# A change to a kernel

A Trainium2 kernel in raw Bass. Each change is traced through the code before it is run; then its result is given, and at the end why.

## The inputs

From the reference program:

~~~python
kernel_name = 'mk_gps_d1_gnn_r8_0aa927'
~~~

The reference program's inputs, by name, type and shape:

~~~text
x: float32 [6250, 256]
src: int32 [200000]
dst: int32 [200000]
L0_gnn_W: float32 [256, 256]
L0_gnn_attn_fc: float32 [4, 128]
L0_gnn_ln_gamma: float32 [256]
L0_gnn_ln_beta: float32 [256]
L0_gnn_ffn_w: float32 [256, 256]
L0_gnn_ffn_b: float32 [256]
L0_mix_Wqkv: float32 [768, 256]
L0_mix_bqkv: float32 [768]
L0_mix_Wproj: float32 [256, 256]
L0_mix_bproj: float32 [256]
L0_mix_temperature: float32 [1, 8, 1, 1]
L0_ffn_gamma: float32 [256]
L0_ffn_beta: float32 [256]
L0_ffn_Wr: float32 [256, 8]
L0_ffn_br: float32 [8]
L0_ffn_W1: float32 [8, 256, 512]
L0_ffn_b1: float32 [8, 512]
L0_ffn_W2: float32 [8, 512, 256]
L0_ffn_b2: float32 [8, 256]
~~~

## The kernel

This version passes the check below. Parts that the changes do not touch are left out, as marked.

~~~python
import math
from contextlib import ExitStack
import numpy as np
import concourse.bass as bass
from concourse import mybir
F32 = mybir.dt.float32
I32 = mybir.dt.int32
BF16 = mybir.dt.bfloat16
ALU = mybir.AluOpType
ACT = mybir.ActivationFunctionType
AX = mybir.AxisListType
P = 128
N = 6250
C = 256
# ... lines 15 to 17 left out
LAST = N - (NT - 1) * P
GH, GD = 4, 64
TW = C + GH
# ... lines 21 to 29 left out
XE, HID = 8, 512
GT = 7
# ... lines 32 to 44 left out
GE = U * P
NGR = -(-E // GE)
STEPS = -(-(NGR + NT - 1) // 4) * 4
LAPS = STEPS // 4
AGT = STEPS - NGR + 1
PLAN = 512
# ... lines 51 to 61 stand in the diff
LN_EPS = 1e-5
SCALE = float(MD) ** 0.25
WIDTH1 = C + 2 * GH
S1_LOADS = 8 + 2 * GH
S4_LOADS = 9
NORMS = 2 * MH + 1
ROOT = math.sqrt(C)
# ... lines 69 to 85 left out
    def __init__(self, engine, sem, idle=None):
        self.engine, self.sem, self.idle, self.count = engine, sem, idle, 0
    def mark(self, instruction):
        instruction.then_inc(self.sem, 1)
        self.count = self.count + 1
# ... lines 91 to 94 left out
    def then(self, instruction, alone=True):
        self.mark(instruction)
        self.settle(alone)
# ... lines 98 to 103 left out
def _build(nc, t, ctx):
    def sb(name, shape, dt=F32):
        return ctx.enter_context(nc.sbuf_tensor(name, shape, dt))
    def sem(name):
        return ctx.enter_context(nc.semaphore(name))
    def over(ap, pattern, offset=0):
        return bass.AP(ap.tensor, ap.offset + offset, [list(ap.ap[0])] + [list(x) for x in pattern])
    table = nc.dram_tensor("table", [NP, TW], F32).ap()
    q_dram = nc.dram_tensor("q_dram", [NP, MH * XD], F32).ap()
    kv_dram = nc.dram_tensor("kv_dram", [NP, PAIRS, KVW], F32).ap()
# ... lines 114 to 120 stand in the diff
    agg = sb("agg", [P, AGT, TW])
    sd_tab = sb("sd_tab", [P, NT, 2 * GH])
    row_tab = sb("row_tab", [P, NT, 2 * GH])
    planes = sb("planes", [P, AGT * 4 * GH])
    row_pl = planes[:, :].bitcast(BF16).rearrange("p (a b n) -> p a b n", a=AGT, b=4)
# ... lines 126 to 131 left out
    away = sb("away", [P, 2, GE], BF16)
# ... lines 133 to 150 left out
    used = [0]
    def carve(*shape, at=None):
        size = int(np.prod(shape))
        start = used[0] if at is None else at
        if at is None:
            used[0] += size
        assert start + size <= ROOM, (start, size)
        v = room[:, start:start + size]
        if len(shape) == 2:
            v = v.rearrange("p (a b) -> p a b", a=shape[0])
        elif len(shape) == 3:
            v = v.rearrange("p (a b c) -> p a b c", a=shape[0], b=shape[1])
        elif len(shape) == 4:
            v = v.rearrange("p (a b c d) -> p a b c d", a=shape[0], b=shape[1], c=shape[2])
        return v
# ... lines 166 to 190 left out
    assert used[0] <= PLAN_AT, used[0]
    used[0] = PLAN_AT
# ... lines 193 to 199 left out
    stage1_end = used[0]
    words = plan[0:1, 0, :].bitcast(I32)
    used[0] = 0
# ... lines 203 to 220 left out
    stage3_end = used[0]
    used[0] = 0
# ... lines 223 to 236 left out
    few = carve(8, XE)
    sums = carve(2, BMAX)
    jacc = carve(2, max(BTILES))
    zidx = carve(len(BATCHES), XE)
    seg_end = carve(XE)
    seg_at = carve(XE)
    jrow = carve(max(BTILES))
# ... lines 244 to 247 left out
    places = carve(2, NT)
    tile_e = carve(TILES)
    tile_r = carve(TILES)
# ... lines 251 to 262 stand in the diff
    stage4_end = used[0]
    assert stage3_end <= stage4_end
    steps_a = col_step[:, :, :].rearrange("p a u -> p (a u)").bitcast(F32)
# ... lines 266 to 269 left out
    b2 = spare[:, :].rearrange("p (e n) -> p e n", e=XE)
    w2 = carve(XE, 4, C)
# ... lines 272 to 281 left out
    zeros = zero_t
    pbank = [ctx.enter_context(nc.psum_tensor(f"bank{i}", [P, 512], F32)) for i in range(8)]
# ... lines 284 to 386 left out
    mask_ready = sem("mask_ready")
    rank_made = sem("rank_made")
    routed = sem("routed")
    listed = sem("listed")
    placed = sem("placed")
# ... lines 392 to 398 stand in the diff
    h_done = sem("h_done")
    ye_made = sem("ye_made")
    ye_done = sem("ye_done")
# ... lines 402 to 404 left out
    out_done = [sem(f"out_done{i}") for i in range(4)]
    kv_parts = sem("kv_parts")
    KL = -(-NT // 4)
# ... lines 408 to 416 stand in the diff
            todo = [(BOFF[b] + at + skew[part], part < 6, g, part) for g, at in zip(range(*BATCHES[b + 1]), begins) for part in skew]
# ... lines 418 to 424 stand in the diff
        for i in range(GT * (last - first)):
            due_rows[BOFF[b] + BTILES[b] + 2 + i].append(GT * first + i)
    batch_of = [b for b, n in enumerate(BTILES) for _ in range(n)]
    tiles_of = [b for b, (first, last) in enumerate(BATCHES) for _ in range(GT * (last - first))]
    def turn(g, ph):
        return 2 * g + ph if g >= BATCHES[0][1] else BATCHES[0][1] * ph + g
    def ff_bank(g, j):
        return pbank[2 if j % 2 == 0 else 3 if g < BATCHES[0][1] else 0]
    def own(g, pair):
        return pair[g if g < BATCHES[0][1] else 0]
# ... lines 435 to 439 left out
    def _(sp):
# ... lines 441 to 443 left out
        def store_tile(a):
            rows = bass.ds(a.n * P, P)
            sp.wait_ge(proj_copied, a.n + 1)
            sp.dma_start(table[rows, :], whs[:, a.slot, :]).then_inc(st_out[a.slot], 16)
            sp.wait_ge(qkn_done, a.n + 1)
            sp.dma_start(q_dram[rows, :], qs[:, a.slot, :]).then_inc(st_out[a.slot], 16)
            sp.dma_start(kv_dram[rows, :, :], kvs[:, a.slot, :, :]).then_inc(st_out[a.slot], 16)
# ... lines 451 to 460 left out
        def load_row(k):
            if k.after(4):
                sp.wait_ge(rows_taken, k.n - 3)
            sp.dma_start(rows_b[:, k.slot, :], rows_dram[bass.ds(k.n, 1), :].rearrange("a n -> (a n)").partition_broadcast(P)).then_inc(row_in[k.slot], 16)
# ... lines 465 to 473 left out
        def load_k(pair, j, s):
# ... lines 475 to 479 left out
            sp.dma_start(unit_in[:, s, :], kv_dram[bass.ds((4 * j + s) * P, P), pair, :]).then_inc(unit_loaded[s], 16)
        def load_q(q, s):
# ... lines 482 to 485 left out
            sp.dma_start(unit_in[:, s, 0:2 * XD], q_dram[bass.ds(q * P, P), s * 2 * XD:(s + 1) * 2 * XD]).then_inc(unit_loaded[s], 16)
        def store_mix(q):
            sp.wait_ge(mix_copied, q + 1)
            sp.dma_start(mix_dram[bass.ds(q * P, P), :], mixo[:, :]).then_inc(mix_stored, 16)
# ... lines 490 to 494 left out
        early += [(w2[:, e, :, :], t["W2"][e].rearrange("(c p) n -> p c n", p=P), s_w4e) for e in range(XE)]
# ... lines 496 to 527 left out
        def load_table(g):
            if g >= BATCHES[0][1]:
                sp.wait_ge(x1_ready, g)
            sp.dma_start(own(g, g_c)[:, :, :], table[g * TOK:(g + 1) * TOK, 0:C].rearrange("(a p) n -> p a n", p=P)).then_inc(table_loaded[g % 2], 16)
        def load_residual(g):
            full = (GT - 1) * P
            if g >= BATCHES[0][1]:
# ... lines 535 to 546 left out
        def prepare(g, part):
            if part == 1:
                load_residual(g)
            if part == 2:
                load_mix(g)
            if part == 3:
                store_x1(g)
            if part == 5 and g + 1 < NG:
                load_table(g + 1)
        def load_first(b):
            for n in range(BOFF[b], BOFF[b] + 3):
                if n == BOFF[b]:
                    sp.wait_ge(listed, b + 1)
# ... lines 560 to 571 stand in the diff
                sp.wait_ge(out_done[s], 16 * (i // 4))
            if i == 0 or tiles_of[i] != tiles_of[i - 1]:
                sp.wait_ge(x1_stored, 16 * BATCHES[tiles_of[i]][1])
            sp.dma_start(x1_t[:, s, :], x1_dram[i * P:(i + 1) * P, :]).then_inc(x1_in[s], 16)
        def store_rows(i):
            rows = P if i < NT - 1 else LAST
            sp.wait_ge(comb_done, i + 1)
            sp.dma_start(t["out"][i * P:i * P + rows, :], x1_t[0:rows, i % 4, :]).then_inc(out_done[i % 4], 16)
# ... lines 580 to 587 left out
        for e in range(XE // 2, XE):
            sp.dma_start(w1[:, e, :], t["W1x"][e]).then_inc(w1_in, 16)
        store_x1(0)
        sp.dma_start(b2[:, :, :].rearrange("p e n -> p (e n)"), t["b2"].rearrange("e n -> (e n)").partition_broadcast(P)).then_inc(s_wb, 16)
        store_x1(1)
        load_table(2)
        sp.wait_ge(x1_stored, 32)
        load_first(0)
        for n in range(ENDS + 3):
            for g, part in due_parts["sp"][n] if n < TILES else ():
                prepare(g, part)
            if 1 <= n <= TILES:
                store_tile(n - 1)
            if n + 3 in BOFF:
                load_first(BOFF.index(n + 3))
            for i in due_rows[n - 3] if n >= 3 else ():
                store_rows(i)
# ... lines 605 to 609 left out
    def _(pool):
        o = Order(pool, pord_s, idle)
        o.mark(pool.memset(ident[:], 0.0))
        o.settle()
        o.mark(pool.affine_select(out=ident[:], in_=ident[:], compare_op=ALU.not_equal, fill=1.0, base=0,
# ... lines 615 to 688 left out
        pool.partition_all_reduce(dmax[:], mxs[:], P, bass.bass_isa.ReduceOp.max).then_inc(s_dmax_all, 1)
        pool.wait_ge(s_sorted_out, 16)
        pool.wait_ge(s_pidx, 1)
        for b in range(4):
            pool.indirect_dma_start(plan[:, b, :].bitcast(I32), None, sorted_dram,
                                    bass.IndirectOffsetOnAxis(ap=pidx[:, b:b + 1], axis=0)).then_inc(s_pgather, 16)
# ... lines 695 to 697 left out
        def take_index(k):
            if k.after(4):
                alone(pool, gathered[k.slot], 16 * U * k.lap)
            pool.tensor_copy(ixbuf[:, k.slot, :].bitcast(I32), col_step[:, bass.ds(k.n, 1), :].rearrange("p a u -> p (a u)")).then_inc(idx_ready, 1)
        def gather(k):
            if k.after(4):
                free = pool.value_load(first_step[0:1, bass.ds(k.n - 3, 1)], min_val=1, max_val=STEPS)
# ... lines 705 to 709 left out
            for u in range(U):
                pool.indirect_dma_start(G[:, k.slot, u, :], None, table,
                                        bass.IndirectOffsetOnAxis(ap=ixbuf[:, k.slot, u:u + 1].bitcast(I32), axis=0)
# ... lines 713 to 730 left out
        pool.partition_all_reduce(mxs[:], dmax[:], P, bass.bass_isa.ReduceOp.max).then_inc(s_mall, 1)
        pool.memset(dsp[:, 16:32], -0.5).then_inc(s_mall, 1)
        pool.iota(jrow[0:1, :], pattern=[[1, max(BTILES)]], base=0, channel_multiplier=0,
# ... lines 734 to 748 left out
        def prepare(g, part):
            if part == 0:
                powers(g, 0)
            if part == 2:
                pool.wait_ge(mix_loaded[g % 2], 16 * (g // 2 + 1))
                mix = own(g, g_c)
                pool.tensor_tensor(mix[:, :, :], mix[:, :, :], b_proj[:, :].unsqueeze(1).to_broadcast([P, GT, C]), ALU.add).then_inc(mix_biased, 1)
            if part == 3:
                powers(g, 1)
            if part == 8:
                b = tiles_of[g * GT]
                pool.wait_ge(routed, g + 1)
                for i in range(GT * g, GT * (g + 1)):
                    for k in range(2):
                        pool.indirect_dma_start(xs_dram[b], bass.IndirectOffsetOnAxis(ap=slots[:, k, i:i + 1].bitcast(I32), axis=0),
                                                agg[:, i, 0:C], None).then_inc(scattered, 16)
        def clear_ends(b):
            pool.wait_ge(listed, b + 1)
            for e in range(XE):
                pool.indirect_dma_start(xs_dram[b], bass.IndirectOffsetOnAxis(ap=zidx[:, b, e:e + 1].bitcast(I32), axis=0),
                                        zeros[:, :], None).then_inc(scattered, 16)
# ... lines 770 to 777 stand in the diff
                pool.wait_ge(comb_done, i - 3)
            for k in range(2):
                pool.indirect_dma_start(yg[:, s, k, :], None, y_dram[b],
                                        bass.IndirectOffsetOnAxis(ap=places[:, k, i:i + 1].bitcast(I32), axis=0)).then_inc(yg_in[s], 16)
        for g, part in ((0, 0), (1, 0), (0, 2), (0, 3), (1, 2), (1, 3), (0, 8), (1, 8)):
            prepare(g, part)
        clear_ends(0)
        for n in range(ENDS):
            for g, part in due_parts["pool"][n] if n < TILES else ():
                if part == "list":
                    clear_ends(g)
                else:
                    prepare(g, part)
            for i in due_rows[n]:
                gather_rows(i)
    @block.scalar
    def _(act):
        o = Order(act, aord_s)
        act.wait_ge(s_prep, 1)
        act.activation(w_h[:, :, C:WIDTH1], pbank[0][:, 0:4 * GH].rearrange("p (c n) -> p c n", c=2), ACT.Copy).then_inc(s_prep_done, 1)
        def load_x(a):
# ... lines 799 to 802 left out
            else:
                act.dma_start(xb[:, a.slot, :], t["x"][bass.ds(a.n * P, P), :]).then_inc(x_loaded[a.slot], 16)
        def stats(a):
# ... lines 806 to 809 left out
            o.then(act.activation(junk[:, 0, :], xb[:, s, :], ACT.Copy, scale=-1.0 / (ROOT * C), accum_out=nmean[:, s, :]))
            act.activation(junk[:, 1, :], xb[:, s, :], ACT.Square, scale=1.0 / ROOT, bias=nmean[:, s, :], accum_out=spread[:, s, :]).then_inc(stats_done, 1)
        def apply(a):
# ... lines 813 to 816 left out
            act.activation(xn[:, s, :], xb[:, s, :], ACT.Identity, scale=rpow[:, s, 2 * MH:NORMS], bias=nbias[:, s, :]).then_inc(xn_done, 1)
        def copy_xt(a):
# ... lines 819 to 822 left out
            act.activation(xnT[:, s, :, :].rearrange("p c n -> p (c n)"), pbank[0 + s][:, 0:2 * P], ACT.Copy).then_inc(xt_copied, 1)
# ... lines 824 to 830 left out
        def scaled(a, part):
# ... lines 832 to 836 left out
            for h in range(MH):
                out = qs[:, s, h * XD:h * XD + MD] if part == 0 else kvs[:, s, h // 2, (h % 2) * XD:(h % 2) * XD + MD]
                j = part * MH + h
                ins = act.activation(out, pbank[2 + s][:, j * MD:(j + 1) * MD], ACT.Copy, scale=rfac[:, s, j:j + 1])
            o.mark(ins)
            if part == 1:
# ... lines 843 to 845 left out
                act.activation(q2[:, :, MD:XD], q2[:, :, 0:x], ACT.Copy)
                act.activation(over(kvs[:, s, 0, :], [[KVW, PAIRS], [XD, 2], [1, x]], MD),
                               over(kvs[:, s, 0, :], [[KVW, PAIRS], [XD, 2], [1, x]]), ACT.Copy).then_inc(qkn_done, 1)
        def copy_proj(a):
# ... lines 850 to 853 left out
            act.activation(kvs[:, s, :, 2 * XD:KVW], pbank[4 + s][:, 0:MH * V1].rearrange("p (a e) -> p a e", a=PAIRS), ACT.Copy)
            act.activation(whs[:, s, :], pbank[6 + s][:, 0:TW], ACT.Copy)
            act.activation(sd_tab[:, bass.ds(a.n, 1), :].rearrange("p a n -> p (a n)"), pbank[6 + s][:, C:WIDTH1], ACT.Copy).then_inc(proj_copied, 1)
# ... lines 857 to 891 left out
        for part in range(2):
# ... lines 893 to 895 left out
        def copy_oht(k):
# ... lines 897 to 899 left out
            i = act.value_load(istep[0:1, bass.ds(k.n, 1)], min_val=0, max_val=AGT - 1)
            o.mark(act.activation(rowt[:, s, :], row_pl[:, bass.ds(i, 1), :, :].rearrange("p a b n -> p (a b n)"), ACT.Copy))
            act.wait_ge(row_in[s], 16 * (k.lap + 1))
            o.mark(act.activation(away[:, s % 2, :], rows_b[:, s, :], ACT.Abs, bias=minus_p[:, 0:1]))
            o.settle()
            act.sem_inc(rows_taken, 1)
            act.activation(OHT[:, s, :, :].rearrange("p u n -> p (u n)"), away[:, s % 2, :], ACT.Relu, scale=-1.0, bias=ones[:, 0:1]).then_inc(oht_done, 1)
# ... lines 907 to 913 left out
        def copy_unit(unit, s, loads):
# ... lines 915 to 917 left out
            act.activation(unit_ps[:, :], unit_in[:, s, 0:2 * XD], ACT.Copy).then_inc(unit_copied, 1)
# ... lines 919 to 952 left out
        def copy_yt():
            act.activation(yT[:, :, :].rearrange("p c n -> p (c n)"), pbank[6][:, 0:2 * P], ACT.Copy).then_inc(yt_copied, 1)
        def copy_yst(q):
            act.wait_ge(y_made, 4 * q + 4)
            for p0 in (0, 64):
                o.mark(act.activation(ysT[p0:p0 + V1, :], pbank[7][p0:p0 + V1, :], ACT.Copy))
            o.settle()
            act.sem_inc(yst_copied, 1)
        def copy_mix(q):
# ... lines 962 to 964 left out
            act.activation(mixo[:, :], pbank[6][:, 0:C], ACT.Copy).then_inc(mix_copied, 1)
        def q_part(q, s):
            first = isinstance(q, int) and q == 0
            for j in range(3):
# ... lines 969 to 973 left out
                act.activation(featT[:, s % 2, lo:lo + w, :].rearrange("p c n -> p (c n)"),
                               pbank[3 + j][:, 0:w * P], ACT.Copy).then_inc(ft_copied, 1)
# ... lines 976 to 985 left out
        for pair in range(PAIRS):
# ... lines 987 to 997 left out
            o.mark(act.activation(kvT[:, 0:512], pbank[5][:, :], ACT.Copy))
            for p0 in (MAIN, MAIN + HEAD2):
                o.mark(act.activation(kvT[:, p0:p0 + HEAD2], pbank[6][:, 0:HEAD2], ACT.Copy))
# ... lines 1001 to 1024 left out
        def copy_transposed(g, ph):
            for j in range(4):
                act.wait_ge(tr_made, turn(g, ph) * 4 + j + 1)
                for c in range(2):
                    w = min(2, GT - 2 * j)
                    o.mark(act.activation(xT[:, c, 2 * j * P:(2 * j + w) * P], pbank[j % 2][:, c * 2 * P:(c * 2 + w) * P], ACT.Copy))
                o.settle()
                act.sem_inc(tr_copied, 1)
        def copy_logits(g):
            act.wait_ge(logt_made, g + 1)
            flat = lT[0:XE, :, :].rearrange("p a n -> p (a n)")
            for hf in range(2):
                o.mark(act.activation(flat[:, hf * (TOK // 2):(hf + 1) * (TOK // 2)], pbank[hf][0:XE, 0:TOK // 2], ACT.Identity, bias=br[0:XE, 0:1]))
            o.settle()
            act.sem_inc(log_copied, 1)
        def prepare(g, part):
            if part == 2:
                copy_transposed(g, 0)
            if part == 5:
                copy_transposed(g, 1)
                copy_logits(g)
            if part == 7:
                act.wait_ge(rexp_ask, g + 1)
                act.activation(rt[:, 7, :, 0], rt[:, 7, :, 0], ACT.Exp).then_inc(rexp_done, 1)
# ... lines 1049 to 1075 stand in the diff
        for g, part in ((0, 2), (1, 2), (0, 5), (1, 5), (0, 7), (1, 7)):
            prepare(g, part)
        act.wait_ge(s_b1, 1)
        for e in range(XE):
            for kc in range(2):
                part = w1[:, e, kc * HID:(kc + 1) * HID]
                o.mark(act.activation(part, part, ACT.Copy, scale=gm[:, kc:kc + 1]))
# ... lines 1083 to 1088 left out
        for n in range(TILES):
            for g, part in due_parts["act"][n]:
                prepare(g, part)
            if n + 1 < TILES:
                copy_tile(n + 1)
            if n + 3 < TILES and n + 3 >= BOFF[batch_of[n + 3]] + 3:
# ... lines 1095 to 1099 left out
    def _(dve):
# ... lines 1101 to 1112 left out
        o.mark(dve.memset(agg[:], 0.0))
# ... lines 1114 to 1119 left out
        for j in range(7):
            o.then(dve.tensor_scalar(flipi[:, 0:1], flip[:, 0:1].bitcast(I32), j, 1, ALU.logical_shift_right, ALU.bitwise_and))
# ... lines 1122 to 1199 left out
        o.then(dve.tensor_scalar(lows[:, 1, :].bitcast(I32), lows[:, 0, :].bitcast(I32), ROWBITS + 7, 63, ALU.logical_shift_right, ALU.bitwise_and))
# ... lines 1201 to 1203 left out
        o.then(dve.tensor_tensor(spots, ident[:, :].unsqueeze(2).to_broadcast([P, P, per_row]),
                                 lows[:, 0, :].unsqueeze(1).to_broadcast([P, P, per_row]), ALU.mult))
# ... lines 1206 to 1244 left out
        part, rest = scratch[:, 0:NT * 8].rearrange("p (t n) -> p t n", t=NT), scratch[:, NT * 8:NT * 16].rearrange("p (t n) -> p t n", t=NT)
# ... lines 1246 to 1314 left out
        def weigh(k, slot):
# ... lines 1316 to 1318 left out
            dve.tensor_tensor(Gw[:, h, :, 0:C].rearrange("p u (h d) -> p u h d", h=GH),
                              G[:, bass.ds(slot, 1), :, 0:C].rearrange("p a u (h d) -> p (a u) h d", h=GH), over_h, ALU.mult).then_inc(gw_done, 1)
# ... lines 1321 to 1336 left out
        def k_features(pair, j, s):
            def used():
# ... lines 1339 to 1344 left out
        def q_features(q, s):
            def used():
# ... lines 1347 to 1446 left out
        def top(values, chosen, best):
            o.then(dve.tensor_reduce(best[:, :, 0], values, AX.X, ALU.max))
            o.then(dve.tensor_tensor(eq, values, best[:, :, 0:1].to_broadcast([P, GT, XE]), ALU.is_equal))
            o.then(dve.tensor_tensor(eq, eq, dsp[:, 32:40].unsqueeze(1).to_broadcast([P, GT, XE]), ALU.mult))
            o.then(dve.tensor_reduce(best[:, :, 1], eq, AX.X, ALU.max))
            o.then(dve.tensor_tensor(chosen, eq, best[:, :, 1:2].to_broadcast([P, GT, XE]), ALU.is_equal))
        def prepare(g, part):
            tiles = slice(g * GT, (g + 1) * GT)
            xg = agg[:, tiles, 0:C]
            gb, gc = own(g, g_b), own(g, g_c)
            if part == 0:
                for hh in range(GH):
                    o.mark(dve.tensor_tensor(xg[:, :, hh * GD:(hh + 1) * GD], xg[:, :, hh * GD:(hh + 1) * GD],
                                             den[:, tiles, hh:hh + 1].to_broadcast([P, GT, GD]), ALU.mult))
# ... lines 1461 to 1478 left out
            if part == 4:
                xn2 = agg[:, tiles, 0:C]
                norm(g, 1, gb, xn2)
                dve.sem_inc(tr_ready, 1)
            if part == 6:
# ... lines 1484 to 1488 left out
                t0 = (g - BATCHES[tiles_of[g * GT]][0]) * GT
# ... lines 1490 to 1506 left out
            if part == 8:
# ... lines 1508 to 1520 left out
                o.then(dve.tensor_tensor(slot[:, :, :], slot[:, :, :], seg_end[:, :].unsqueeze(1).to_broadcast([P, GT, XE]), ALU.add))
                o.then(dve.tensor_tensor(seg_end[:, :], seg_end[:, :], va[:, GT - 1, :], ALU.add))
                t0 = (g - BATCHES[tiles_of[g * GT]][0]) * GT
# ... lines 1524 to 1533 left out
        def segments(b):
            o.mark(dve.tensor_scalar(seg_at[:, :], dsp[:, 8:16], float(SEG[b]), None, ALU.mult))
            o.then(dve.tensor_scalar(seg_end[:, :], dsp[:, 8:16], float(SEG[b]), None, ALU.mult))
        def make_list(b):
            padded, shifted, step = few[:, 1, :], few[:, 2, :].bitcast(I32), few[:, 3, :]
# ... lines 1539 to 1548 stand in the diff
            while d < XE:
                o.mark(dve.tensor_tensor(eb_[:, d:XE], ea[:, d:XE], ea[:, 0:XE - d], ALU.add))
                o.mark(dve.tensor_copy(eb_[:, 0:d], ea[:, 0:d]))
                o.settle()
                ea, eb_ = eb_, ea
                d *= 2
            n = BTILES[b]
            here = slice(BOFF[b], BOFF[b] + n)
            shape = [1, n, XE - 1]
            behind, moved = past[0:1, 0, 0:n * (XE - 1)].rearrange("p (a e) -> p a e", e=XE - 1), past[0:1, 1, 0:n * (XE - 1)].rearrange("p (a e) -> p a e", e=XE - 1)
            o.then(dve.tensor_tensor(behind, jrow[0:1, 0:n].unsqueeze(2).to_broadcast(shape), ea[0:1, 0:XE - 1].unsqueeze(1).to_broadcast(shape), ALU.is_ge))
            o.mark(dve.tensor_reduce(jacc[0:1, 0, 0:n], behind, AX.X, ALU.add))
# ... lines 1561 to 1574 stand in the diff
                o.then(dve.tensor_tensor(picked[:, 0:nt, :], chosen, few[:, 7, :].unsqueeze(1).to_broadcast([P, nt, XE]), ALU.mult))
                o.then(dve.tensor_reduce(sums[:, k, 0:nt], picked[:, 0:nt, :], AX.X, ALU.add))
                o.then(dve.tensor_tensor(sums[:, k, 0:nt], sums[:, k, 0:nt], seats[:, k, 0:nt], ALU.add))
# ... lines 1578 to 1591 stand in the diff
            dve.wait_ge(x1_in[s], 16 * (i // 4 + 1))
            o.then(dve.scalar_tensor_tensor(x1_t[:, s, :], yg[:, s, 0, :], wts[:, i, 0:1], x1_t[:, s, :], ALU.mult, ALU.add))
            dve.scalar_tensor_tensor(x1_t[:, s, :], yg[:, s, 1, :], wts[:, i, 1:2], x1_t[:, s, :], ALU.mult, ALU.add).then_inc(comb_done, 1)
        o.mark(dve.tensor_copy(gn_bb[:, :, :], gn_b[:, :].unsqueeze(2).to_broadcast([P, 2, P])))
        o.settle()
        dve.sem_inc(s_fold, 1)
        o.then(dve.tensor_scalar(dsp[:, 32:40], dsp[:, 8:16], -1.0, float(XE), ALU.mult, ALU.add))
# ... lines 1599 to 1611 left out
        o.then(dve.tensor_tensor(den[:, :, :], mxs[:].unsqueeze(1).to_broadcast([P, NT, GH]), row_tab[:, :, GH:2 * GH], ALU.subtract))
# ... lines 1613 to 1615 left out
        o.then(dve.tensor_tensor(den[:, :, :], den[:, :, :], agg[:, 0:NT, C:TW], ALU.add))
        o.then(dve.reciprocal(den[:, :, :], den[:, :, :]))
        for g, part in ((0, 0), (0, 1), (1, 0), (1, 1), (0, 3), (0, 4), (1, 3), (1, 4), (0, 6), (0, 8), (0, 7), (1, 6), (1, 8)):
            prepare(g, part)
        make_list(0)
        prepare(1, 7)
        segments(1)
        dve.wait_ge(s_b1, 1)
        b1 = w1[:, :, 2 * HID:W1W]
        dve.tensor_tensor(b1, b1, pbank[5][:, 0:4 * XE].rearrange("p (e c) -> p e c", e=XE), ALU.add).then_inc(b1_done, 1)
        dve.wait_ge(s_wb, 16)
        for n in range(ENDS + 2):
            for g, part in due_parts["dve"][n] if n < TILES else ():
                if part == "list":
                    make_list(g)
                    if g + 1 < len(BATCHES):
                        segments(g + 1)
                else:
                    prepare(g, part)
# ... lines 1635 to 1639 left out
    def _(pe):
# ... lines 1641 to 1647 left out
        def transpose_x(a):
# ... lines 1649 to 1652 left out
            for c in range(2):
                ins = pe.transpose(pbank[s][:, c * P:(c + 1) * P], xn[:, s, c * P:(c + 1) * P], ident[:])
            ins.then_inc(xt_made, 1)
        def project(a):
# ... lines 1657 to 1662 left out
            for bank, w, width, bias in ((2, w_qk, 2 * C, b_qk), (4, w_v, MH * V1, b_v), (6, w_h, WIDTH1, None)):
                out = pbank[bank + s][:, 0:width]
                for c in range(2):
                    ins = pe.matmul(out, xnT[:, s, c, :], w[:, c, :], start=(c == 0), stop=(c == 1 and bias is None))
                if bias is not None:
                    ins = pe.matmul(out, row[0:1, :], bias[0:1, 0:width], start=False, stop=True)
# ... lines 1669 to 1688 left out
        for part in range(2):
            pe.wait_ge(s_pint, part + 1)
            for b in range(4):
                if part:
                    pe.wait_ge(s_pTc, b + 1)
                for u in range(U):
                    ins = pe.transpose(pbank[b][:, u * P:(u + 1) * P], planf[:, part, b, u * P:(u + 1) * P], ident[:])
                ins.then_inc(s_pT, 1)
            if part == 0:
                for b in range(4):
                    ins = pe.matmul(pbank[4][0:65, b * P:(b + 1) * P], picks[:, b, :], ident[:], start=True, stop=True)
# ... lines 1700 to 1702 left out
        def open_kv():
            for bnk, w in ((5, MAIN), (6, HEAD2)):
                z = zero_b[:].unsqueeze(1).to_broadcast([P, 4, P]) if w == MAIN else zero_b[:, 0:w]
                pe.matmul(pbank[bnk][:, 0:w], zero_b[:], z, start=True, stop=False, skip_group_check=True)
        def row_scores(k):
# ... lines 1708 to 1713 left out
            pe.matmul(out, ones_b[:], neg_big[:], start=True, stop=False, skip_group_check=True)
            for u in range(U):
                for j in range(4):
                    ins = pe.matmul(out[:, u * w:(u + 1) * w], OHT[:, s, u, :], rowt[:, s, j * w:(j + 1) * w],
                                    start=False, stop=(j == 3), skip_group_check=True)
# ... lines 1719 to 1729 left out
        def kv_part(pair, j, s):
            pe.wait_ge(feat_done, 3 * (NT * pair + 4 * j + s + 1))
            for hh in range(2):
                v1 = unit_in[:, s, 2 * XD + hh * V1:2 * XD + (hh + 1) * V1]
                for bnk, f in ((5, feat[:, s % 2, hh, :]), (6, feat_tail[:, s % 2, hh, :])):
                    ins = pe.matmul(pbank[bnk][HEAD2 * hh:HEAD2 * hh + V1, 0:MAIN if bnk == 5 else HEAD2], v1, f,
                                    start=False, stop=False, skip_group_check=True)
            ins.then_inc(kv_parts, 1)
        def kv_turn(pair):
# ... lines 1739 to 1741 left out
            for c in range(4):
                ins = pe.transpose(pbank[7][:, c * P:(c + 1) * P], kvT[:, c * P:(c + 1) * P], ident[:])
            ins.then_inc(kvc_made, 1)
            pe.wait_ge(kvc_copied, 2 * pair + 1)
            pe.transpose(pbank[7][:, 0:P], kvT[:, MAIN:MAIN + 2 * HEAD2], ident[:]).then_inc(kvc_made, 1)
        def ft_part(q, s):
            first = isinstance(q, int) and q == 0
            pe.wait_ge(feat_done, 3 * (NT * PAIRS + 4 * q + s + 1))
            for j in range(3):
# ... lines 1751 to 1753 left out
                for x in range(4 if j < 2 else 1):
                    src = feat[:, s % 2, j, x * P:(x + 1) * P] if j < 2 else feat_tail[:, s % 2, :, :].rearrange("p h n -> p (h n)")
                    ins = pe.transpose(pbank[3 + j][:, x * P:(x + 1) * P], src, ident[:])
                ins.then_inc(ft_made, 1)
        def y_part(q, s):
# ... lines 1759 to 1762 left out
            pe.matmul(out[0:HEAD2 + V1, :], kv_tail[:, s, :], featT[:, s % 2, 2 * FCH, :], start=True, stop=False, skip_group_check=True)
            for c in range(FCH):
                for hh in range(2):
                    ins = pe.matmul(out[HEAD2 * hh:HEAD2 * hh + V1, :], kvm[:, 2 * s + hh, c, :], featT[:, s % 2, hh * FCH + c, :],
                                    start=False, stop=(c == FCH - 1), skip_group_check=True)
            ins.then_inc(y_made, 1)
        def tail_part(q, s):
            if s == 0:
# ... lines 1771 to 1773 left out
                for j in range(4):
                    ins = pe.transpose(pbank[6][:, j * P:j * P + 64 + V1], ysT[0:64 + V1, j * P:(j + 1) * P], ident[0:64 + V1, 0:64 + V1])
                ins.then_inc(untr_made, 1)
            if s == 1:
                pe.wait_ge(y_done, q + 1)
                for c in range(2):
                    ins = pe.transpose(pbank[6][:, c * P:(c + 1) * P], ysb[:, c * P:(c + 1) * P], ident[:])
# ... lines 1781 to 1828 left out
        def transposes(g, ph):
            pe.wait_ge(tr_ready, turn(g, ph) + 1)
            for j in range(4):
# ... lines 1832 to 1834 left out
                for jj in range(min(2, GT - 2 * j)):
                    for c in range(2):
                        src = agg[:, g * GT + 2 * j + jj, c * P:(c + 1) * P] if ph else own(g, g_c)[:, 2 * j + jj, c * P:(c + 1) * P]
                        ins = pe.transpose(pbank[j % 2][:, (2 * c + jj) * P:(2 * c + jj + 1) * P], src, ident[:])
                ins.then_inc(tr_made, 1)
        def prepare(g, part):
            if part == 2:
                transposes(g, 0)
            if part == 3:
                pe.wait_ge(tr_copied, (turn(g, 0) + 1) * 4)
                if g:
                    pe.wait_ge(ff_copied, g * GT)
                if g >= BATCHES[0][1]:
                    pe.wait_ge(routed, g)
                for j in range(GT):
                    if j >= 2:
                        pe.wait_ge(ff_copied, g * GT + j - 1)
                    for c in range(2):
                        ins = pe.matmul(ff_bank(g, j)[:, 0:C], xT[:, c, j * P:(j + 1) * P], ffw[:, c, :], start=(c == 0), stop=(c == 1))
                    ins.then_inc(ff_made, 1)
            if part == 5:
                pe.wait_ge(ff_made, (g + 1) * GT)
                transposes(g, 1)
                pe.wait_ge(tr_copied, (turn(g, 1) + 1) * 4)
                for hf in range(2):
                    for c in range(2):
                        ins = pe.matmul(pbank[hf][0:XE, 0:TOK // 2], wr[:, c, :], xT[:, c, hf * (TOK // 2):(hf + 1) * (TOK // 2)],
                                        start=(c == 0), stop=(c == 1))
                ins.then_inc(logt_made, 1)
            if part == 6:
                pe.wait_ge(log_copied, g + 1)
                pe.wait_ge(ff_copied, max(g + 1, BATCHES[0][1]) * GT)
                if g:
                    pe.wait_ge(routed, g)
                for j in range(GT):
                    ins = pe.transpose(pbank[2][:, j * XE:(j + 1) * XE], lT[0:XE, j, :], ident[0:XE, 0:XE])
                ins.then_inc(log_made, 1)
            if part == 8:
                pe.wait_ge(mask_ready, g + 1)
                src = both[:, :, :].rearrange("p a e -> p (a e)")
                pe.matmul(pbank[2][:, 64:64 + GT * XE], tri[:, :], src, start=True, stop=True, skip_group_check=True)
                pe.matmul(pbank[2][:, 128:128 + GT * XE], ones[:, :], src, start=True, stop=True, skip_group_check=True).then_inc(rank_made, 1)
        def turn_tile(n):
            s = n % 3
            pe.wait_ge(xs_in[s], 16 * (n // 3 + 1))
# ... lines 1880 to 1907 stand in the diff
            pe.matmul(pbank[2][:, 0:C], gn_bb[:, c, :], ffw[:, c, :], start=(c == 0), stop=(c == 1))
        for c in range(2):
            ins = pe.matmul(pbank[2][0:XE, C:C + 1], wr[:, c, :], bt[:, c:c + 1], start=(c == 0), stop=(c == 1))
        ins.then_inc(s_fold, 1)
        pe.wait_ge(s_fold, 3)
        for g, part in ((0, 2), (0, 3), (1, 2), (1, 3), (0, 5), (0, 6), (1, 5), (0, 8), (1, 6), (1, 8)):
            prepare(g, part)
        pe.wait_ge(w1_in, 16 * XE)
        for e in range(XE):
            for c in range(4):
                for kc in range(2):
                    ins = pe.matmul(pbank[5][:, 4 * e + c:4 * e + c + 1], w1[:, e, kc * HID + c * P:kc * HID + (c + 1) * P], bt[:, kc:kc + 1],
                                    start=(kc == 0), stop=(kc == 1))
# ... lines 1921 to 1924 left out
        for n in range(TILES):
            for g, part in due_parts["pe"][n]:
                prepare(g, part)
# ... lines 1928 to 1933 left out
INPUTS = ("x", "src", "dst", "W", "WT", "attn_fc", "ln_gamma", "ln_beta", "ffn_w", "ffn_b", "WqkvT", "bqkv",
          "WprojT", "bproj", "temp", "gamma", "beta", "Wr", "br", "W1x", "W2", "b2")
def kernel(**inputs):
# ... lines 1937 to 1945 left out
    w1 = _np.asarray(g["W1"]).reshape(XE, 2, P, HID).transpose(0, 2, 1, 3).reshape(XE, P, 2 * HID)
    laid["W1x"] = _np.concatenate([w1, _np.asarray(g["b1"]).reshape(XE, HID // P, P).transpose(0, 2, 1)], axis=2)
    nc = _bacc.Bacc("TRN2", target_bir_lowering=False, num_devices=1)
    arrays, t = {}, {}
    for name in INPUTS:
        a = _np.ascontiguousarray(laid[name])
        arrays["in_" + name] = a
        t[name] = nc.dram_tensor("in_" + name, a.shape, mybir.dt.from_np(a.dtype), kind="ExternalInput").ap()
    t["out"] = nc.dram_tensor("out", (N, C), F32, kind="ExternalOutput").ap()
# ... lines 1955 to 1957 left out
~~~

## The check

Each version is built for the chip and then run in the instruction-level simulator with its race detector on. The run must end, and the outputs must be finite and agree with the reference within bounds. A version can fail by a data race, a semaphore race, a deadlock, NaN or inf, wrong values, a read of memory that it has not written, or a refusal by the build. The simulator fills memory that was never written with NaN and refuses most reads of bytes that still belong to an earlier tile.

## Change 1, to the kernel above

~~~diff
--- before.py
+++ after.py
@@ -51,11 +51,12 @@
 BIG = float(2.0 ** 100)
 ROOM = 29472
 BATCHES = ((0, 2), (2, 5), (5, 7))
-BTILES = [2 * GT * (b - a) + XE - 1 for a, b in BATCHES]
+TT = 2 * P
+BTILES = [2 * GT * (b - a) * P // TT + XE - 1 for a, b in BATCHES]
 BOFF = [sum(BTILES[:i]) for i in range(len(BATCHES))]
 TILES = sum(BTILES)
 BMAX = max(b - a for a, b in BATCHES) * GT
-SEG = [P * (GT * (b - a) + 1) for a, b in BATCHES]
+SEG = [P * GT * (b - a) + TT for a, b in BATCHES]
 TRASH = XE * SEG[-1]
 XROWS = [XE * n + (2 * P if b == len(BATCHES) - 1 else 0) for b, n in enumerate(SEG)]
 W1W = 2 * HID + HID // P
@@ -114,7 +115,7 @@
     mix_dram = nc.dram_tensor("mix_dram", [NP, C], F32).ap()
     x1_dram = nc.dram_tensor("x1_dram", [NP, C], F32).ap()
     xs_dram = [nc.dram_tensor(f"xs_dram{b}", [n, C], F32).ap() for b, n in enumerate(XROWS)]
-    y_dram = [nc.dram_tensor(f"y_dram{b}", [n * P, C], F32).ap() for b, n in enumerate(BTILES)]
+    y_dram = [nc.dram_tensor(f"y_dram{b}", [n * TT, C], F32).ap() for b, n in enumerate(BTILES)]
     rows_dram = nc.dram_tensor("rows_dram", [PLAN, GE], BF16).ap()
     sorted_dram = nc.dram_tensor("sorted_dram", [P * KEYS // GE, GE], I32).ap()
     ident = sb("ident", [P, P])
@@ -251,12 +252,15 @@
     past = lT[:, :, :].rearrange("p a n -> p (a n)")[:, 0:2 * max(BTILES) * (XE - 1)].rearrange("p (a n) -> p a n", a=2)
     w1 = carve(XE, W1W)
     early_at = used[0]
-    x_t = carve(3, C)
-    xT_t = carve(2, 2, P)
-    h_t = carve(2, 4, P)
+    xT_t = carve(2, 2, TT)
     w1_t = carve(2, W1W)
+    carve(2 * GT * C - (used[0] - early_at))
     zero_t = carve(C)
-    y_t = planes[:, 0:3 * C].rearrange("p (a n) -> p a n", a=3)
+    y_t = [planes[:, 0:2 * C].rearrange("p (h n) -> p h n", h=2),
+           away[:, :, :].rearrange("p a n -> p (a n)").bitcast(F32).rearrange("p (h n) -> p h n", h=2)]
+    freed = agg[:, 0:GT * BATCHES[0][1], :].rearrange("p a n -> p (a n)")
+    x_t = freed[:, 0:3 * 2 * C].rearrange("p (a h n) -> p a h n", a=3, h=2)
+    h_t = freed[:, 3 * 2 * C:3 * 2 * C + 2 * 4 * TT].rearrange("p (a c n) -> p a c n", a=2, c=4)
     assert used[0] - C - early_at >= 2 * GT * C
     g_b = [gb, carve(GT, C, at=early_at)]
     g_c = [gc, carve(GT, C, at=early_at + GT * C)]
@@ -392,7 +396,7 @@
     scattered = sem("scattered")
     w1_in = sem("w1_in")
     xs_in = [sem(f"xs_in{i}") for i in range(3)]
-    y_out = [sem(f"y_out{i}") for i in range(3)]
+    y_out = [sem(f"y_out{i}") for i in range(2)]
     xt_made4 = sem("xt_made4")
     xt_copied4 = sem("xt_copied4")
     h_made = sem("h_made")
@@ -408,9 +412,10 @@
     LAPS_K = PAIRS * KL
     assert NT % 4 == 1 and LAPS_K + NT < LAPS - 1
     due_sums = [(12 + a * 160 // NT, a) for a in range(NT)]
-    SKEW = {"dve": {0: 0, 1: 1, 3: 4, 4: 6, 6: 9, 7: 10, 8: 11}, "act": {2: 3, 5: 8, 7: 10}, "pe": {2: 3, 3: 4, 5: 8, 6: 9, 8: 10},
-            "pool": {0: 0, 2: 4, 3: 5, 8: 11}, "sp": {1: 1, 2: 4, 3: 7, 5: 8}}
-    BEGIN = {0: (0, 9, 18), 1: (0, 10)}
+    SKEW = {"dve": {0: 0, 1: 1, 3: 3, 4: 4, 6: 6, 7: 7, 8: 8}, "act": {2: 2, 5: 5, 7: 7}, "pe": {2: 2, 3: 3, 5: 5, 6: 6, 8: 7},
+            "pool": {0: 0, 2: 3, 3: 4, 8: 8}, "sp": {1: 1, 2: 3, 3: 5, 5: 6}}
+    LISTED = 8
+    BEGIN = {0: (0, 5, 10), 1: (0, 8)}
     due_parts = {name: [[] for _ in range(TILES)] for name in SKEW}
     for name, skew in SKEW.items():
         for b, begins in BEGIN.items():
@@ -418,7 +423,7 @@
             for n, _, g, part in sorted(todo):
                 due_parts[name][n].append((g, part))
             if name in ("dve", "pool"):
-                due_parts[name][BOFF[b] + begins[-1] + 11].append((b + 1, "list"))
+                due_parts[name][BOFF[b] + begins[-1] + LISTED].append((b + 1, "list"))
     ENDS = TILES + GT * (BATCHES[-1][1] - BATCHES[-1][0]) + 2
     due_rows = [[] for _ in range(ENDS + 4)]
     for b, (first, last) in enumerate(BATCHES):
@@ -560,12 +565,13 @@
                     sp.wait_ge(scattered, 32 * GT * BATCHES[b][1] + 16 * XE * (b + 1))
                 if n >= 3:
                     sp.wait_ge(xt_made4, n - 2)
-                r = sp.value_load(tile_r[0:1, n:n + 1].bitcast(I32), min_val=0, max_val=XE * SEG[b] - P)
-                sp.dma_start(x_t[:, n % 3, :], xs_dram[b][bass.ds(r, P), :]).then_inc(xs_in[n % 3], 16)
+                r = sp.value_load(tile_r[0:1, n:n + 1].bitcast(I32), min_val=0, max_val=XE * SEG[b] - TT)
+                sp.dma_start(x_t[:, n % 3, :, :], xs_dram[b][bass.ds(r, TT), :].rearrange("(h p) n -> p h n", p=P)).then_inc(xs_in[n % 3], 16)
         def store_tile(n):
             b = batch_of[n]
             sp.wait_ge(ye_done, n + 1)
-            sp.dma_start(y_dram[b][(n - BOFF[b]) * P:(n - BOFF[b] + 1) * P, :], y_t[:, n % 3, :]).then_inc(y_out[n % 3], 16)
+            rows = y_dram[b][(n - BOFF[b]) * TT:(n - BOFF[b] + 1) * TT, :].rearrange("(h p) n -> p h n", p=P)
+            sp.dma_start(rows, y_t[n % 2][:, :, :]).then_inc(y_out[n % 2], 16)
         def load_x1(i):
             s = i % 4
             if i >= 4:
@@ -770,8 +776,8 @@
         def gather_rows(i):
             b, s = tiles_of[i], i % 4
             if i == 0 or tiles_of[i - 1] != b:
-                for k in range(3):
-                    pool.wait_ge(y_out[k], 16 * len(range(k, BOFF[b] + BTILES[b], 3)))
+                for k in range(2):
+                    pool.wait_ge(y_out[k], 16 * len(range(k, BOFF[b] + BTILES[b], 2)))
             if i == 0 or tiles_of[i - 1] != b:
                 pool.wait_ge(placed, b + 1)
             if i >= 4:
@@ -1049,27 +1055,28 @@
         def copy_tile(n):
             act.wait_ge(xt_made4, n + 1)
             if n >= 2:
-                act.wait_ge(h_made, n - 1)
-            act.activation(xT_t[:, n % 2, :, :].rearrange("p c n -> p (c n)"), pbank[3][:, 0:2 * P], ACT.Copy).then_inc(xt_copied4, 1)
+                act.wait_ge(h_made, 2 * (n - 1))
+            act.activation(xT_t[:, n % 2, :, :].rearrange("p c n -> p (c n)"), pbank[3][:, :], ACT.Copy).then_inc(xt_copied4, 1)
         def load_tile(n):
             b = batch_of[n]
-            r = act.value_load(tile_r[0:1, n:n + 1].bitcast(I32), min_val=0, max_val=XE * SEG[b] - P)
+            r = act.value_load(tile_r[0:1, n:n + 1].bitcast(I32), min_val=0, max_val=XE * SEG[b] - TT)
             act.wait_ge(xt_made4, n - 2)
-            act.dma_start(x_t[:, n % 3, :], xs_dram[b][bass.ds(r, P), :]).then_inc(xs_in[n % 3], 16)
+            act.dma_start(x_t[:, n % 3, :, :], xs_dram[b][bass.ds(r, TT), :].rearrange("(h p) n -> p h n", p=P)).then_inc(xs_in[n % 3], 16)
         def hidden(n):
-            act.wait_ge(h_made, n + 1)
-            if n >= 2:
-                act.wait_ge(ye_made, n - 1)
-            for c in range(4):
-                ins = act.activation(h_t[:, n % 2, c, :], pbank[4 + n % 2][:, c * P:(c + 1) * P], ACT.Gelu,
-                                     bias=w1_t[:, n % 2, 2 * HID + c:2 * HID + c + 1])
-            ins.then_inc(h_done, 1)
+            for part in range(2):
+                act.wait_ge(h_made, 2 * n + part + 1)
+                if part == 0 and n >= 2:
+                    act.wait_ge(ye_made, n - 1)
+                for c in range(2 * part, 2 * part + 2):
+                    ins = act.activation(h_t[:, n % 2, c, :], pbank[4 + part][:, (c % 2) * TT:(c % 2 + 1) * TT], ACT.Gelu,
+                                         bias=w1_t[:, n % 2, 2 * HID + c:2 * HID + c + 1])
+                ins.then_inc(h_done, 1)
         def take_w1(n):
             if n == 0 or batch_of[n] != batch_of[n - 1]:
                 act.wait_ge(listed, batch_of[n] + 1)
             e = act.value_load(tile_e[0:1, n:n + 1].bitcast(I32), min_val=0, max_val=XE - 1)
             if n >= 2:
-                act.wait_ge(h_done, n - 1)
+                act.wait_ge(h_done, 2 * (n - 1))
             act.activation(w1_t[:, n % 2, :], w1[:, bass.ds(e, 1), :].rearrange("p a n -> p (a n)"), ACT.Copy).then_inc(w1_taken, 1)
         act.wait_ge(eps_ask, 1)
         act.activation(den[:, :, :], den[:, :, :], ACT.Exp).then_inc(eps_done, 1)
@@ -1539,10 +1546,10 @@
             o.mark(dve.tensor_scalar(few[:, 6, :], seg_end[:, :], minus_p[:, 0:1], None, ALU.subtract))
             o.then(dve.tensor_tensor(few[:, 0, :], seg_end[:, :], seg_at[:, :], ALU.subtract))
             o.mark(dve.tensor_copy(zidx[:, b, :].bitcast(I32), few[:, 6, :]))
-            o.then(dve.tensor_scalar(shifted, few[:, 0, :], float(P - 1), None, ALU.add))
-            o.then(dve.tensor_scalar(shifted, shifted, 7, None, ALU.logical_shift_right))
+            o.then(dve.tensor_scalar(shifted, few[:, 0, :], float(TT - 1), None, ALU.add))
+            o.then(dve.tensor_scalar(shifted, shifted, int(math.log2(TT)), None, ALU.logical_shift_right))
             o.then(dve.tensor_copy(padded, shifted))
-            o.mark(dve.tensor_scalar(step, padded, -float(P), float(SEG[b]), ALU.mult, ALU.add))
+            o.mark(dve.tensor_scalar(step, padded, -float(TT), float(SEG[b]), ALU.mult, ALU.add))
             ea, eb_ = few[:, 4, :], few[:, 5, :]
             o.then(dve.tensor_copy(ea, padded))
             d = 1
@@ -1561,14 +1568,14 @@
             o.then(dve.tensor_tensor(moved, behind, step[0:1, 0:XE - 1].unsqueeze(1).to_broadcast(shape), ALU.mult))
             o.mark(dve.tensor_copy(tile_e[0:1, here].bitcast(I32), jacc[0:1, 0, 0:n]))
             o.then(dve.tensor_reduce(jacc[0:1, 1, 0:n], moved, AX.X, ALU.add))
-            o.then(dve.scalar_tensor_tensor(jacc[0:1, 1, 0:n], jrow[0:1, 0:n], float(P), jacc[0:1, 1, 0:n], ALU.mult, ALU.add))
+            o.then(dve.scalar_tensor_tensor(jacc[0:1, 1, 0:n], jrow[0:1, 0:n], float(TT), jacc[0:1, 1, 0:n], ALU.mult, ALU.add))
             o.then(dve.tensor_scalar(jacc[0:1, 0, 0:n], jacc[0:1, 1, 0:n], seg_end[0:1, XE - 1:XE], None, ALU.min))
             o.then(dve.tensor_copy(tile_r[0:1, here].bitcast(I32), jacc[0:1, 0, 0:n]))
             dve.sem_inc(listed, 1)
             nt = GT * (BATCHES[b][1] - BATCHES[b][0])
             t0 = GT * BATCHES[b][0]
             o.then(dve.tensor_tensor(few[:, 7, :], ea, padded, ALU.subtract))
-            o.then(dve.tensor_scalar(few[:, 7, :], few[:, 7, :], float(P), None, ALU.mult))
+            o.then(dve.tensor_scalar(few[:, 7, :], few[:, 7, :], float(TT), None, ALU.mult))
             o.then(dve.tensor_tensor(few[:, 7, :], few[:, 7, :], seg_at[:, :], ALU.subtract))
             for k in range(2):
                 chosen = mask[:, k, 0:nt * XE].rearrange("p (a e) -> p a e", e=XE)
@@ -1578,14 +1585,15 @@
                 o.then(dve.tensor_copy(places[:, k, t0:t0 + nt].bitcast(I32), sums[:, k, 0:nt]))
             dve.sem_inc(placed, 1)
         def second(n):
-            s = n % 3
+            s = n % 2
             if n == 0 or batch_of[n] != batch_of[n - 1]:
                 dve.wait_ge(listed, batch_of[n] + 1)
             e = dve.value_load(tile_e[0:1, n:n + 1].bitcast(I32), min_val=0, max_val=XE - 1)
             dve.wait_ge(ye_made, n + 1)
-            if n >= 3:
-                dve.wait_ge(y_out[s], 16 * (n // 3))
-            dve.tensor_tensor(y_t[:, s, :], pbank[6 + n % 2][:, 0:C], b2[:, bass.ds(e, 1), :].rearrange("p a n -> p (a n)"), ALU.add).then_inc(ye_done, 1)
+            if n >= 2:
+                dve.wait_ge(y_out[s], 16 * (n // 2))
+            dve.tensor_tensor(y_t[s][:, :, :], pbank[6 + s][:, :].rearrange("p (h n) -> p h n", h=2),
+                              b2[:, bass.ds(e, 1), :].to_broadcast([P, 2, C]), ALU.add).then_inc(ye_done, 1)
         def combine(i):
             s = i % 4
             dve.wait_ge(yg_in[s], 32 * (i // 4 + 1))
@@ -1880,28 +1888,31 @@
             if n >= 1:
                 pe.wait_ge(xt_copied4, n)
             for c in range(2):
-                ins = pe.transpose(pbank[3][:, c * P:(c + 1) * P], x_t[:, s, c * P:(c + 1) * P], ident[:])
+                for h in range(2):
+                    ins = pe.transpose(pbank[3][:, c * TT + h * P:c * TT + (h + 1) * P], x_t[:, s, h, c * P:(c + 1) * P], ident[:])
             ins.then_inc(xt_made4, 1)
         def first(n):
             pe.wait_ge(w1_taken, n + 1)
             pe.wait_ge(xt_copied4, n + 1)
-            if n >= 2:
-                pe.wait_ge(h_done, n - 1)
-            for c in range(4):
-                for kc in range(2):
-                    ins = pe.matmul(pbank[4 + n % 2][:, c * P:(c + 1) * P], w1_t[:, n % 2, kc * HID + c * P:kc * HID + (c + 1) * P],
-                                    xT_t[:, n % 2, kc, :], start=(kc == 0), stop=(kc == 1), skip_group_check=True)
-            ins.then_inc(h_made, 1)
+            for part in range(2):
+                if n >= 1:
+                    pe.wait_ge(h_done, 2 * (n - 1) + part + 1)
+                for c in range(2 * part, 2 * part + 2):
+                    for kc in range(2):
+                        ins = pe.matmul(pbank[4 + part][:, (c % 2) * TT:(c % 2 + 1) * TT], w1_t[:, n % 2, kc * HID + c * P:kc * HID + (c + 1) * P],
+                                        xT_t[:, n % 2, kc, :], start=(kc == 0), stop=(kc == 1), skip_group_check=True)
+                ins.then_inc(h_made, 1)
         def second(n):
             if n == 0 or batch_of[n] != batch_of[n - 1]:
                 pe.wait_ge(listed, batch_of[n] + 1)
             e = pe.value_load(tile_e[0:1, n:n + 1].bitcast(I32), min_val=0, max_val=XE - 1)
-            pe.wait_ge(h_done, n + 1)
+            pe.wait_ge(h_done, 2 * (n + 1))
             if n >= 2:
                 pe.wait_ge(ye_done, n - 1)
-            for c in range(4):
-                ins = pe.matmul(pbank[6 + n % 2][:, 0:C], h_t[:, n % 2, c, :], w2[:, bass.ds(e, 1), c, :].rearrange("p a n -> p (a n)"),
-                                start=(c == 0), stop=(c == 3))
+            for h in range(2):
+                for c in range(4):
+                    ins = pe.matmul(pbank[6 + n % 2][:, h * C:(h + 1) * C], h_t[:, n % 2, c, h * P:(h + 1) * P],
+                                    w2[:, bass.ds(e, 1), c, :].rearrange("p a n -> p (a n)"), start=(c == 0), stop=(c == 3), skip_group_check=True)
             ins.then_inc(ye_made, 1)
         pe.wait_ge(s_fold, 1)
         for c in range(2):
~~~

### Trace

1. Hunks in order.
- Constants: `TT = 256`. `BTILES` becomes 14+7, 21+7 and 14+7, so 21, 28, 21; `BOFF` 0, 21, 49; `TILES` 70. `SEG` becomes 1792+256=2048, 2688+256=2944, 2048.
- `y_dram` rows grow to `n * TT`.
- Carve: `x_t` and `h_t` move into `agg` tiles 0 to 13. `y_t` becomes two buffers in `planes` and `away`. `xT_t` widens, and `w1_t` shifts.
- `y_out` drops to 2 semaphores.
- `SKEW`, `BEGIN` and `LISTED` are retimed.
- SP loads and stores move 256 rows; the Pool `y_out` waits use stride 2.
- ACT: `copy_tile`, `load_tile`, `hidden` (two parts, banks 4 and 5) and `take_w1`.
- DVE: list arithmetic uses `TT`; `second` writes two halves.
- PE: four transposes into bank 3, `first` in two parts, `second` in two halves of bank 6 or 7.

2. Sizes. `x_t` takes 3·2·256=1536 words and `h_t` takes 2·4·256=2048, in all 3584. `agg` tiles 0 to 13 hold 14·260=3640, so both fit. `xT_t` is 1024 and `w1_t` 2056, so the filler is 3584−3080=504, positive, and the assert holds with equality. `y_t[1]` needs 512 fp32 words from `away`, which gives `GE` words. The transposes at `u * P` in one bank limit `GE` to 512, and the line setting `U` is left out. Nothing printed contradicts 512.

3. Does `x_t` overwrite `agg` rows that are still being scattered? The scatter reads `agg[:, i, 0:C]`, and SP waits on `32 * GT * BATCHES[b][1] + 16 * XE * (b + 1)` = 448+128=576 before tile 0. That total is every scatter of groups 0 and 1 plus the clears. Later groups use tiles 14 and up. `h_t` is written only after `h_made`, which follows the load. The `scattered` wait closes it.

4. PSUM and semaphores, tile by tile.
- `first(0)` raises `h_made` to 1 and then 2; `first(1)` part 0 waits `h_done` 1 and part 1 waits 2, so bank 4 and then bank 5 is evacuated before rewriting. At n=69 part 1 waits 2·68+2=138, the last part of tile 68.
- `copy_tile(2)` waits `h_made` 2, so both parts of tile 0 have read slot 0 of `xT_t`.
- `take_w1(2)` waits `h_done` 2.
- PE `second(2)` waits `ye_done` 1, which frees bank 6.
- The two halves share a bank and each opens with `start=True`. The Trainium skill's PSUM page says this clears the bank's written bits and not its data; the first half is already complete, so its sums stand.

5. `y_t`: DVE at n=2 waits `y_out[0]` ≥ 16, meaning tile 0 is stored; at n=69 it waits `y_out[1]` ≥ 544, meaning 34 stores. Only one store per semaphore is in flight. `gather_rows(0)` waits for 11 and 10 stores for 21 tiles, which are the right counts. The DVE sum takes one PSUM input and one SBUF input, a legal pair.

6. `w1_t` now spans words 1024 to 3080 from `early_at`, while `g_b[1]` spans 0 to 1792. Before, `w1_t` began at 2304, beyond `g_b[1]`. Can `take_w1(0)` overwrite words that the `store_x1(1)` DMA is reading? SP waits `x1_stored` 32 before `load_first(0)`, but the printed `take_w1(0)` waits only `listed`. A `copy_tile(0)` placed before it would order the pair; the ACT lines that decide this (1083 to 1088) are left out. It stays possible, not shown.

7. Schedule. Groups 2, 3 and 4 begin at 0, 5 and 10, and the list comes at 18. SP calls `load_first(1)` at n=18, waiting for `listed` 2 and for `xt_made4` up to 21. It has stored tiles to 17 by then, so DVE can finish `second(19)`, which needs tile 17 stored. PE needs `ye_done` no further than that to turn tile 20. No cycle appears in the printed lines. `ENDS` is 86, and the last row is due at 72+13=85.

8. List arithmetic. A segment holds at most 1792 rows in batch 0, and its padding reaches at most 255 rows more, so 2048 holds it. Tile row starts are `j*256` plus the steps, capped at `seg_end` of the last expert, at most 7·2048+1792=16128. `XE * SEG - TT` is 16128 too, so bounds hold.

9. Who writes the padding rows? A tile now reads 256 rows from `xs_dram[b]`. Token rows come from the scatter in Pool part 8. The tail comes from `clear_ends`, which neither the diff nor any printed line changes: one indirect DMA per expert, with index `zidx[:, b, e:e + 1]` and source `zeros[:, :]`. The index is `seg_end - minus_p`, with `minus_p` holding −p as its use in `Abs` shows, so rows `seg_end` to `seg_end+127`. That is 128 rows, enough for the old padding of at most 127, while the new padding reaches 255.

10. Follow it with numbers. If an expert has 266 rows, it gets two tiles covering rows 0 to 511. Rows 0 to 265 are scattered, 266 to 393 are zeroed, and 394 to 511 have no writer. Any count whose remainder mod 256 is 1 to 127 does this. Spare tiles do it regardless: their start is capped at `seg_end[7]`, so they read 256 rows there, of which only the first 128 are zeroed. Batch 0 has a spare tile unless the eight rounded counts sum to exactly 21. Each batch has its own `xs_dram`, so no earlier batch filled those rows, and no printed line initialises it.

11. Those rows land in `x_t`, go through `pe.transpose`, the matmul and Gelu. The old-size clear is therefore met at the first short tile of batch 0, before any output. The unread rows of `y_dram` would not reach `out` by themselves, but the read of never-written DRAM precedes that.

12. Weighing. The unwritten padding rows depend on data only, and with eight experts over three batches some tile must be expected to reach them on every schedule. The `w1_t` overlap with the store is only possible. The forecast is a failure by reading rows of `xs_dram` that were never written, seen as NaN fill; a report of NaN would be the neighbouring form.

Verdict before the run: it reads memory that it has not written, or goes out of bounds (chance of passing: 6 in 100).

### Result

The version produced NaN or inf.

~~~text
NonfiniteError: xs_dram0 has 30976 nan elements, 47.265625%
~~~

## Trying a fix

Steps 9 and 10 found it. 30976 elements are 121 rows of 256, and 47.265625% is of a 65536-element tile. The other 135 are 7 token rows plus the 128 cleared. The second 128 rows need clearing; a wait also closes step 6's possible overlap.

~~~diff
--- before.py
+++ after.py
@@ -265,4 +265,5 @@
     g_b = [gb, carve(GT, C, at=early_at)]
     g_c = [gc, carve(GT, C, at=early_at + GT * C)]
+    zfar = carve(len(BATCHES), XE)
     stage4_end = used[0]
     assert stage3_end <= stage4_end
@@ -563,5 +564,5 @@
                 if n == BOFF[b]:
                     sp.wait_ge(listed, b + 1)
-                    sp.wait_ge(scattered, 32 * GT * BATCHES[b][1] + 16 * XE * (b + 1))
+                    sp.wait_ge(scattered, 32 * GT * BATCHES[b][1] + 32 * XE * (b + 1))
                 if n >= 3:
                     sp.wait_ge(xt_made4, n - 2)
@@ -772,6 +773,7 @@
             pool.wait_ge(listed, b + 1)
             for e in range(XE):
-                pool.indirect_dma_start(xs_dram[b], bass.IndirectOffsetOnAxis(ap=zidx[:, b, e:e + 1].bitcast(I32), axis=0),
-                                        zeros[:, :], None).then_inc(scattered, 16)
+                for index in (zidx, zfar):
+                    pool.indirect_dma_start(xs_dram[b], bass.IndirectOffsetOnAxis(ap=index[:, b, e:e + 1].bitcast(I32), axis=0),
+                                            zeros[:, :], None).then_inc(scattered, 16)
         def gather_rows(i):
             b, s = tiles_of[i], i % 4
@@ -1078,4 +1080,6 @@
             if n >= 2:
                 act.wait_ge(h_done, 2 * (n - 1))
+            if n == 0:
+                act.wait_ge(x1_stored, 32)
             act.activation(w1_t[:, n % 2, :], w1[:, bass.ds(e, 1), :].rearrange("p a n -> p (a n)"), ACT.Copy).then_inc(w1_taken, 1)
         act.wait_ge(eps_ask, 1)
@@ -1547,4 +1551,5 @@
             o.then(dve.tensor_tensor(few[:, 0, :], seg_end[:, :], seg_at[:, :], ALU.subtract))
             o.mark(dve.tensor_copy(zidx[:, b, :].bitcast(I32), few[:, 6, :]))
+            o.mark(dve.tensor_scalar(zfar[:, b, :].bitcast(I32), few[:, 6, :], float(P), None, ALU.add))
             o.then(dve.tensor_scalar(shifted, few[:, 0, :], float(TT - 1), None, ALU.add))
             o.then(dve.tensor_scalar(shifted, shifted, int(math.log2(TT)), None, ALU.logical_shift_right))
~~~

Each expert now gets 256 zero rows after its tokens, still inside its segment, since `SEG` leaves `TT` spare rows. The `scattered` total counts both clears. `zfar` adds 24 words where the moved buffers alone freed 776, so room should suffice. The ACT wait needs only the first two stores, which do not depend on `take_w1`. Left-out aliases of the shifted `w2`, or a race or schedule fault hidden by the early NaN, remain the main risks. Chance of passing: 72 in 100.

The patched version deadlocked.

~~~text
DeadlockException: Deadlock detected!
simulate(): machine quiescent with 29 timeline(s) still parked — deadlock:
  core 0 I-15228: parked on SemWait { wait: SyncWait { sync_type: semaphore, id: 194, ant_name: Some("table_loaded1"), wait_mode: sem_ge_imm, wait_value: Some(32), wait_reg: None }, receive_overhead_ns: 7 }
  core 0 I-15230: parked on DeviceAcquire { device: Engine { engine: DVE, component: WAIT_STAGE }, role: OTHER, parts: DeviceParts { mask: 65535, mode: 0 } }
  core 0 I-15231: parked on DeviceAcquire { device: Engine { engine: DVE, component: WAIT_STAGE }, role: OTHER, parts: DeviceParts { mask: 65535, mode: 0 } }
  core 0 I-15232: parked on DeviceAcquire { device: Engine { engine: DVE, component: WAIT_STAGE }, role: OTHER, parts: DeviceParts { mask: 65535, mode: 0 } }
[cut]
~~~

### A second try, on top of the first

The NaN fault is gone and a schedule fault that it hid now shows. `table_loaded1` at 32 means group 3's table, the second load on that semaphore. SP issues it in part 5 of group 2, now at n=6. Group 3 begins at n=5, and its DVE part 0 likely holds the parked wait, ahead of that turn's `second`. SP cannot pass `store_tile(4)` at n=5 without `ye_done` 5, so neither moves. Before the change the load stood at 8 and group 3 at 9; the retimed `SKEW` and `BEGIN` inverted that. The load has to come one turn before the next group: skew 4. It stays after `load_mix` at 3, and its `x1_ready` wait still guards `g_c`. Groups 4 and 6 are served likewise. The message is cut, so SP's own line is not shown.

~~~diff
--- before.py
+++ after.py
@@ -415,5 +415,5 @@
     due_sums = [(12 + a * 160 // NT, a) for a in range(NT)]
     SKEW = {"dve": {0: 0, 1: 1, 3: 3, 4: 4, 6: 6, 7: 7, 8: 8}, "act": {2: 2, 5: 5, 7: 7}, "pe": {2: 2, 3: 3, 5: 5, 6: 6, 8: 7},
-            "pool": {0: 0, 2: 3, 3: 4, 8: 8}, "sp": {1: 1, 2: 3, 3: 5, 5: 6}}
+            "pool": {0: 0, 2: 3, 3: 4, 8: 8}, "sp": {1: 1, 2: 3, 3: 5, 5: 4}}
     LISTED = 8
     BEGIN = {0: (0, 5, 10), 1: (0, 8)}
~~~

Group 3's table is now requested at n=4, before `store_tile(3)`, so DVE finds it without SP needing a later DVE turn. The request waits for `x1_ready` 3, likely raised in DVE part 3 at n=3, which needs nothing from SP beyond `load_mix` at n=3. `store_x1` now follows the load, which is safe if it reads `gb`, as `norm` suggests. A further cycle or race in left-out lines is the main risk. Chance of passing: 66 in 100.

The patched version passed the check.

The run passes, so the NaN fill and the deadlock are both gone; it was not run on a chip. The patch cures both faults and keeps the 256-row tiles. It costs `XE` more indirect DMAs per batch, and it puts a wait for `x1_stored` 32 into `take_w1(0)`. No run tested that wait alone. The second try's placing of the parked wait in DVE part 0, and of the `second` that raises `ye_done` to 5 behind that wait, rests on left-out lines. The run shows that skew 4 is early enough, not that the load has to come one turn before the next group; skew 5 was not tried.

## Why change 1 failed

The clear has to cover the longest tail that a tile load can read. With 128-row tiles the padding was at most 127 rows and a spare tile read exactly 128, so one row per partition from `zeros[:, :]` was enough. That unwritten memory reads as NaN comes from the statement of the check; the row arithmetic is the code's.

The second fault has its own rule. A load that an engine awaits has to be issued at a turn that SP can reach without that engine's later work. The old skews kept this between groups 2 and 3 by a margin of one turn, and the retiming lost it.

Harm of the unwritten rows on a chip is unclear: the gathered rows are real seats only, and whether a stale NaN would spread in `pe.transpose` is not known here (not run).

The trace in hindsight. The forecast of a failure and its cause were right, though the form named first, a read of unwritten memory, was not the one reported. Steps 9 and 10 decided it, and step 12 named the NaN report as the neighbouring form.

Step 7 found no cycle in the printed lines, but it followed `load_first(1)` at n=18 and did not compare the turn of `load_table(3)` with the start of group 3. The deadlock lay there, and the wait that closes it stands in a left-out line.

Step 6 rested on left-out lines too: the order of `take_w1(0)` and the `store_x1(1)` read is not settled by the printed lines. Step 2 left the `GE` = 512 doubt open; the patched version builds and passes with the `away` view unchanged.

To carry over. When the rows read per tile grow, recompute the longest padding tail and the spare tile's read, and compare both with the row count of the code that zeroes them, even if that code is not in the diff. When turns are retimed, check for each group that SP can still issue its loads without any work that the awaiting engine does only after its wait.
